# A change to a kernel

A Trainium2 kernel in Tile. Each change is traced through the code before it is run; then its result is given, and at the end why.

## The inputs

From the reference program:

~~~python
kernel_name = 'mk_gps_d1_gnn_r16_1fc262'
~~~

The reference program's inputs, by name, type and shape:

~~~text
x: float32 [3125, 256]
src: int32 [100000]
dst: int32 [100000]
L0_gnn_theta_w: float32 [256, 256]
L0_gnn_theta_b: float32 [256]
L0_gnn_phi_w: float32 [256, 256]
L0_gnn_phi_b: float32 [256]
L0_mix_w_qkv: float32 [1536, 256]
L0_mix_w_out: float32 [256, 512]
L0_mix_b_out: float32 [256]
L0_ffn_Wr: float32 [256, 8]
L0_ffn_br: float32 [8]
L0_ffn_ln_g: float32 [8, 256]
L0_ffn_ln_b: float32 [8, 256]
L0_ffn_W1: float32 [8, 256, 1024]
L0_ffn_b1: float32 [8, 1024]
L0_ffn_W2: float32 [8, 1024, 256]
L0_ffn_b2: float32 [8, 256]
~~~

## The kernel

This version passes the check below. Parts that the changes do not touch are left out, as marked.

~~~python
from contextlib import ExitStack
import concourse.bass as bass
import concourse.tile as tile
from concourse import mybir
from concourse._compat import with_exitstack
from concourse.masks import make_identity
F32 = mybir.dt.float32
BF16 = mybir.dt.bfloat16
I32 = mybir.dt.int32
I16 = mybir.dt.int16
U32 = mybir.dt.uint32
AF = mybir.ActivationFunctionType
OP = mybir.AluOpType
AX = mybir.AxisListType
PSUM = bass.MemoryType.PSUM
DRAM = bass.MemoryType.DRAM
P = 128
N = 3125
NT = 25
NP = NT * P
TAIL = N - (NT - 1) * P
D = 256
NE = 100000
T = 782
EP = P * T
HEADS, DH = 8, 64
INNER = HEADS * DH
E = 8
H = 1024
FC = H // P
SM = 4 + FC
EPS = 1e-5
NEG = -1.0e38
GROUPS = ((12, 25), (6, 12), (1, 6), (0, 1))
STEPS = (240, 161, 228, 153)
CAPS = (512, 256, 256)
G = len(GROUPS)
COL = [sum(STEPS[:g]) for g in range(G + 1)]
W = 8
WN = 5
LAG, STORED, PER_MIX = 6, 4, 6
PER_TILE = (5, 7, 4)
TICK = 1.25
ROWS = 256
KEYS = 391
KR = EP // KEYS
DUMP = NP
MAGIC = 1597463007.0
@with_exitstack
def gps_layer(ctx: ExitStack, tc: tile.TileContext, x, src, dst, thetaT, phiT, gbias, wq, wkvT,
              woT, bout, wr, br, small, w12, b2, out):
    nc = tc.nc
    keep = ctx.enter_context(tc.tile_pool(name="keep", bufs=1))
    dram = ctx.enter_context(tc.tile_pool(name="dram", bufs=1, space=DRAM))
    clock = {"now": 0.0, "edges": 0, "tasks": 0, "pe": 0.0}
    def on_pe(us):
        clock["pe"] = max(clock["pe"], clock["now"]) + us / TICK
    def row_index(ap):
        return bass.IndirectOffsetOnAxis(ap=ap, axis=0)
    issued = []
    ahead = []
    def behind(now):
        for a in now:
            for b in ahead:
                tc.add_manual_dep(a.ins, b.ins.name, mybir.DependencyInfo(
                    mybir.DependencyClass.NoSync, mybir.DependencyReason.DATA), reason="issue order")
        ahead[:] = now
        issued.extend(now)
    moved = []
    def move(queue, to, of):
        now = queue.dma_start(to, of)
        if moved:
            tc.add_manual_dep(now.ins, moved[-1].ins.name, mybir.DependencyInfo(
                mybir.DependencyClass.NoSync, mybir.DependencyReason.DATA), reason="issue order")
        moved[:] = [now]
    def gather(to, table, index):
        got = nc.gpsimd.indirect_dma_start(out=to, out_offset=None, in_=table, in_offset=row_index(index))
        behind([got])
    def scatter(*rows):
        put = []
        for table, index, of in rows:
            put.append(nc.gpsimd.indirect_dma_start(out=table, out_offset=row_index(index), in_=of, in_offset=None))
            for b in put[:-1]:
                tc.declare_no_dep(put[-1].ins, b.ins, reason="distinct rows")
        behind(put)
    b_d = dram.tile([NP, D], F32, name="b_d")
    s_d = dram.tile([EP + 1, D], F32, name="s_d")
    xs_d = [dram.tile([E * cap + 2 * P * (GROUPS[g][1] - GROUPS[g][0]), D], F32, name=f"xs_d{g}")
            for g, cap in enumerate(CAPS)]
    ys_d = [dram.tile([E * cap + 1, D], F32, name=f"ys_d{g}") for g, cap in enumerate(CAPS)]
    ident = keep.tile([P, P], F32, name="ident")
    make_identity(nc, ident)
    win = ExitStack()
    wide = win.enter_context(tc.tile_pool(name="win", bufs=WN))
    mm = win.enter_context(tc.tile_pool(name="mm", bufs=2, space=PSUM))
    early = ExitStack()
    ea = early.enter_context(tc.tile_pool(name="early", bufs=1))
    apart = keep.tile([P, P], F32, name="apart")
    nc.gpsimd.iota(apart, pattern=[[1, P]], base=0, channel_multiplier=-1, allow_small_or_imprecise_dtypes=True)
    before = keep.tile([P, P], F32, name="before")
    nc.vector.tensor_scalar(before, apart, 0.0, None, op0=OP.is_gt)
    def to_next(pool, apart):
        one_more = pool.tile([P, P], F32, name="one_more")
        nc.vector.tensor_scalar(one_more, apart, -1.0, None, op0=OP.is_equal)
        wraps = pool.tile([P, P], F32, name="wraps")
        nc.vector.tensor_scalar(wraps, apart, float(P - 1), None, op0=OP.is_equal)
        return one_more, wraps
    following = to_next(ea, apart)
    one_less = ea.tile([P, P], F32, name="one_less")
    nc.vector.tensor_scalar(one_less, apart, 1.0, None, op0=OP.is_equal)
    wraps_b = ea.tile([P, P], F32, name="wraps_b")
    nc.vector.tensor_scalar(wraps_b, apart, float(1 - P), None, op0=OP.is_equal)
    ones = keep.tile([P, P], F32, name="ones")
    nc.vector.memset(ones, 1.0)
    count = keep.tile([P, E], F32, name="count")
    nc.gpsimd.iota(count, pattern=[[1, E]], base=0, channel_multiplier=0, allow_small_or_imprecise_dtypes=True)
    one_h = keep.tile([P, 1], BF16, name="one_h")
    nc.vector.memset(one_h, 1.0)
    node = keep.tile([P, NT], F32, name="node")
    nc.gpsimd.iota(node, pattern=[[P, NT]], base=0, channel_multiplier=1, allow_small_or_imprecise_dtypes=True)
    lane = node[:, 0:1]
    eps = keep.tile([P, 1], F32, name="eps")
    nc.vector.memset(eps, EPS)
    real = keep.tile([P, 1], F32, name="real")
    nc.vector.tensor_scalar(real, lane, float(TAIL), None, op0=OP.is_lt)
    dstI = ea.tile([P, T], I32, name="dstI")
    srcI = keep.tile([P, T], I32, name="srcI")
    cut = keep.tile([P, T], F32, name="cut")
    x_sb = keep.tile([P, NT, D], F32, name="x_sb")
    SPLIT = GROUPS[0][0]
    xn_lo = keep.tile([P, SPLIT, D], F32, name="xn_lo")
    xn_hi = keep.tile([P, NT - SPLIT, D], F32, name="xn_hi")
    def xn2(i):
        return xn_lo[:, i, :] if i < SPLIT else xn_hi[:, i - SPLIT, :]
    def xnT(i, c=None):
        rows = xn2(i).rearrange("p (c k) -> p c k", c=2)
        return rows if c is None else rows[:, c, :]
    end_i = keep.tile([P, NT], I32, name="end_i")
    to_node = keep.tile([P, G, NT], F32, name="to_node")
    through = keep.tile([P, G, P], BF16, name="through")
    am_w = keep.tile([P, 2, 2 * D], F32, name="am_w")
    bias = keep.tile([1, 2 * D], F32, name="bias")
    wr_sb = keep.tile([P, 2, E], F32, name="wr_sb")
    br_sb = keep.tile([1, E], F32, name="br_sb")
    b2_sb = keep.tile([E, D], F32, name="b2_sb")
    sm = keep.tile([P, SM, E], F32, name="sm")
    table = keep.tile([P, 1], F32, name="table")
    bad = keep.tile([P, 2 * G - 1], F32, name="bad")
    share = keep.tile([P, 2, NT], F32, name="share")
    slot_i = keep.tile([P, 2, NT], I32, name="slot_i")
    from_i = keep.tile([P, 2, NT], I32, name="from_i")
    full = keep.tile([P, E], F32, name="full")
    nc.vector.memset(bad, 0.0)
    def rows_of(of, g):
        return of[P * COL[g]:P * COL[g + 1]].rearrange("(p t) -> p t", t=STEPS[g])
    x_rows = x[0:(NT - 1) * P].rearrange("(i p) d -> p i d", p=P)
    def load_x():
        nc.vector.memset(x_sb[:, NT - 1, :], 0.0)
        for i0 in range(0, NT - 1, 6):
            move(nc.sync, x_sb[:, i0:i0 + 6, :], x_rows[:, i0:i0 + 6, :])
        move(nc.sync, x_sb[0:TAIL, NT - 1, :], x[(NT - 1) * P:N])
    def moments(pool, of, n):
        st = pool.tile([P, nc.vector.BN_STATS_DIM], F32, name=f"st{n}")
        nc.vector.bn_stats(st, of)
        mv = pool.tile([P, nc.vector.BN_AGGR_DIM], F32, name=f"mv{n}")
        nc.vector.bn_aggr(mv, st)
        return mv[:, 0:1], mv[:, 1:2]
    def normalize(to, of, mean, rs):
        nc.vector.tensor_scalar(to, of, mean, rs, op0=OP.subtract, op1=OP.mult)
    def norm_stages(work, ps, i, wb=None, b_rows=None, held=None):
        mean, var = moments(work, x_sb[:, i, :], 0)
        rs = work.tile([P, 1], F32, name="rs")
# ... lines 173 to 175 left out
        xn = work.tile([P, D], F32, name="xn")
        normalize(xn, x_sb[:, i, :], mean, rs)
        tr = ps.tile([P, 2, P], F32, name="tr")
# ... lines 179 to 183 left out
        if wb is not None:
            bp = ps.tile([P, D], F32, name="bp")
# ... lines 186 to 188 left out
            if i % 5 == 0:
                held["bt"] = work.tile([P, 5, D], F32, name="bt", bufs=2)
            nc.scalar.copy(held["bt"][:, i % 5, :], bp)
            if i % 5 == 4:
                move(nc.sync, b_rows[:, i - 4:i + 1, :], held["bt"])
    def skewed(pieces, stages, also):
        pieces = list(pieces)
        for k in range(len(pieces) + max(ago for _, ago in stages)):
            for stage, ago in stages:
                if 0 <= k - ago < len(pieces):
                    next(pieces[k - ago], None)
            if k in also:
                also[k]()
    def search(pool, work, ps, flat):
        table = flat.rearrange("(r t) -> r t", t=KEYS)
        ends = work.tile([P, 2], I32, name="ends")
        with nc.allow_non_contiguous_dma(reason="one edge of each run"):
            for k in range(2):
                move(nc.sync, ends[:, k:k + 1], table[k * P:(k + 1) * P, KEYS - 1:KEYS])
        ends_f = work.tile([P, 2], F32, name="ends_f")
        nc.vector.tensor_copy(ends_f, ends)
        row = work.tile([P, NP], I16, name="row")
        nc.gpsimd.iota(row, pattern=[[1, NP]], base=0, channel_multiplier=0)
        past_p = ps.tile([P, NT, 2], F32, name="past_p")
        for k in range(2):
            past = work.tile([P, NP], BF16, name="past")
# ... lines 215 to 217 left out
        run = pool.tile([P, NT], F32, name="run")
        nc.vector.tensor_reduce(run, past_p, AX.X, OP.add)
        keys = {}
        def fetch():
            run_i = pool.tile([P, NT], I32, name="run_i")
            nc.vector.tensor_copy(run_i, run)
            for i in reversed(range(NT)):
                keys[i] = pool.tile([P, KEYS], I32, name=f"keys{i}")
                gather(keys[i], table, run_i[:, i:i + 1])
        return run, keys, fetch
    def places(pool, ps, run, keys, bound, following):
        upto = pool.tile([P, NT + 1], F32, name="upto")
        nc.vector.memset(upto[:, NT:NT + 1], 0.0)
        for i in reversed(range(NT)):
            hit = pool.tile([P, KEYS], BF16, name="hit", bufs=2)
# ... lines 233 to 236 left out
        next_p = ps.tile([P, NT], F32, name="mm")
# ... lines 238 to 240 left out
        has = pool.tile([P, NT], F32, name="has")
# ... lines 242 to 245 left out
    def borders(pool, ps, firsts, lasts, ok, following):
        n = len(firsts)
        fl = pool.tile([P, 2, n + 1], F32, name="fl")
        for g in range(n):
# ... lines 250 to 253 left out
        next_p = ps.tile([P, n], F32, name="mm")
# ... lines 255 to 257 left out
        to = pool.tile([P, n], F32, name="to")
        nc.vector.tensor_tensor(to, fl[:, 1, 0:n], next_p, OP.not_equal)
        nc.vector.tensor_scalar(to, to, ok, None, op0=OP.mult)
        valid = pool.tile([P, n], F32, name="valid")
        nc.vector.tensor_scalar(valid, fl[:, 1, 0:n], 0.0, None, op0=OP.is_ge)
        nc.vector.tensor_tensor(to, to, valid, OP.mult)
        dump = pool.tile([P, 1], F32, name="dump")
# ... lines 265 to 270 left out
        new = pool.tile([P, P], F32, name="new")
        rows = pool.tile([P, 2, P], F32, name="rows")
        for g in range(n):
            rows_p = ps.tile([P, 2, P], F32, name="mm")
# ... lines 275 to 277 left out
            if g == 0:
                nc.vector.memset(new[:, 0:1], 1.0)
            else:
                nc.vector.tensor_tensor(new[:, 0:1], rows_p[:, 0, 0:1], rows[:, 1, P - 1:P], OP.not_equal)
            rows = pool.tile([P, 2, P], F32, name="rows")
# ... lines 283 to 287 left out
    def cuts(dstI, lo, hi):
        nc.vector.tensor_tensor(cut[:, lo + 1:hi], dstI[:, lo + 1:hi], dstI[:, lo:hi - 1], OP.not_equal)
        nc.vector.tensor_scalar(cut[:, lo + 1:hi], cut[:, lo + 1:hi], NEG, None, op0=OP.mult)
    def fold(g, j, t, last):
        if last is not None:
            nc.vector.scalar_tensor_tensor(g[:, j, :], last, cut[:, t:t + 1], g[:, j, :], op0=OP.add, op1=OP.max)
        return g[:, j, :]
    def carry(pool, ps, g, last, chain, carried):
        lt_p = ps.tile([P, 2, P], F32, name="mm")
# ... lines 297 to 300 left out
        st = pool.tile([P, 2, P], F32, name="ct", bufs=2)
        for c in range(2):
            nc.vector.tensor_tensor_scan(st[:, c, :], through[:, g, :], lt_p[:, c, :],
                                         chain[0][:, c, P - 1:P] if chain else 0.0, op0=OP.add, op1=OP.max)
        chain[:] = [st]
        yield 2
        cr_p = ps.tile([P, D], F32, name="mm")
# ... lines 308 to 311 left out
        cr = pool.tile([P, D + 1], F32, name=f"cr{g}", bufs=1)
# ... lines 313 to 315 left out
    def last_rows(work, i, table):
        r1 = work.tile([P, D], F32, name="r1", bufs=4)
        gather(r1, table, end_i[:, i:i + 1])
        return r1
    def without_edges(ps, i):
        am = ps.tile([P, 2 * D], F32, name="mm")
        nc.tensor.matmul(am, ones[0:1, :], bias, start=True, stop=False)
        for c in range(2):
            nc.tensor.matmul(am, xnT(i, c), am_w[:, c, :], start=False, stop=False)
        nc.tensor.matmul(am[:, D:2 * D], ident, x_sb[:, i, :], start=False, stop=True)
        on_pe(3.1)
        yield 3
        nc.scalar.copy(xn2(i), am[:, 0:D])
        nc.scalar.copy(x_sb[:, i, :], am[:, D:2 * D])
    def roots(work, v):
        y = work.tile([P, 2], F32, name="root")
        nc.vector.tensor_scalar(y.bitcast(I32), v.bitcast(I32), -0.5, MAGIC, op0=OP.mult, op1=OP.add)
        nc.vector.tensor_scalar(v, v, -0.5, None, op0=OP.mult)
        for _ in range(3):
            t = work.tile([P, 2], F32, name="root_t")
            nc.vector.tensor_mul(t, y, y)
            nc.vector.tensor_mul(t, t, v)
            nc.vector.scalar_tensor_tensor(y, t, 1.5, y, op0=OP.add, op1=OP.mult)
        return y
    def token_tile(work, ps, i, r1, slices, carried, top, top_i, newton=False, then=None):
        xi = x_sb[:, i, :]
        at_once = then is not None
        def after(ticks):
            return min(ticks, 1) if at_once else ticks
        picks = []
        for g in slices:
            picks.append(work.tile([P, P], F32, name="oh", bufs=G))
            nc.vector.tensor_scalar(picks[-1], apart, to_node[:, g, i:i + 1], None, op0=OP.is_equal)
        yield after(3)
        while slices[-1] not in carried:
            yield 1
        r2 = ps.tile([P, D + 1], F32, name="am")
        for k, g in enumerate(slices):
            nc.tensor.matmul(r2, picks[k], carried[g], start=(k == 0), stop=(k == len(slices) - 1))
        on_pe(0.65 * len(slices))
        yield after(3)
        none = work.tile([P, 1], F32, name="none")
# ... lines 358 to 364 left out
        rs = work.tile([P, 2], F32, name="rs1")
# ... lines 366 to 368 left out
        if newton:
            rs = roots(work, rs)
            yield 1
        else:
            nc.scalar.activation(rs, rs, AF.Sqrt)
            yield after(4)
            nc.vector.reciprocal(rs, rs)
        off = work.tile([P, 1], F32, name="off")
        nc.vector.scalar_tensor_tensor(off, mean, -1.0, rs[:, 0:1], op0=OP.mult, op1=OP.mult)
        xt = work.tile([P, D], F32, name="xt")
        nc.scalar.activation(xt, xi, AF.Identity, bias=off, scale=rs[:, 0:1])
        if then:
            nc.scalar.activation(table, eps, AF.Gelu)
            both = work.tile([P, 1], F32, name="both")
            nc.vector.tensor_mul(both, rs[:, 0:1], rs[:, 1:2])
            normalize(xn2(i), xi, mean, both)
            then()
        else:
            nc.scalar.activation(xn2(i), xt, AF.Copy, scale=rs[:, 1:2])
        yield after(3)
        tr = ps.tile([P, 2, P], F32, name="mm")
# ... lines 390 to 393 left out
        xtT = work.tile([P, 2, P], F32, name="xtT", bufs=1)
        nc.scalar.copy(xtT, tr)
        yield after(2)
        lg = ps.tile([P, E], F32, name="mm")
        nc.tensor.matmul(lg, ones[0:1, :], br_sb, start=True, stop=False)
        for c in range(2):
            nc.tensor.matmul(lg, xtT[:, c, :], wr_sb[:, c, :], start=False, stop=(c == 1))
        on_pe(0.5)
        yield after(4)
        nc.vector.max(top, lg)
        nc.vector.max_index(top_i, top, lg)
    def shares(ro, i0, i1, top, top_i, made):
        nt = i1 - i0
        s0, s1 = share[:, 0, i0:i1], share[:, 1, i0:i1]
        nc.vector.tensor_sub(s1, top[:, :, 0], top[:, :, 1])
        nc.scalar.activation(s1, s1, AF.Tanh, scale=0.5)
        which = ro.tile([P, nt, 2], F32, name="which")
        nc.vector.tensor_copy(which, top_i[:, :, 0:2])
        pick = ro.tile([P, 2, nt, E], F32, name="pick")
        for k in range(2):
            nc.vector.tensor_tensor(pick[:, k], which[:, :, k:k + 1].to_broadcast([P, nt, E]),
                                    count[:, None, :].to_broadcast([P, nt, E]), OP.is_equal)
        made.append(pick)
        yield 3
        nc.vector.tensor_scalar(s0, s1, 0.5, 0.5, op0=OP.mult, op1=OP.add)
        nc.vector.tensor_scalar(s1, s1, -0.5, 0.5, op0=OP.mult, op1=OP.add)
    def slots(ro, ps, g, half, i0, i1, pick, taken):
        first, cap = GROUPS[g][0], CAPS[g]
        of_group = (GROUPS[g][1] - first) * P
        nt = i1 - i0
        took = ro.tile([P, nt, E], F32, name="took")
        nc.vector.tensor_add(took, pick[:, 0], pick[:, 1])
        if i1 == NT:
            nc.vector.tensor_scalar(took[:, nt - 1, :], took[:, nt - 1, :], real, None, op0=OP.mult)
        cnt_p = ps.tile([P, 2, nt, E], F32, name="mm")
        nc.tensor.matmul(cnt_p[:, 0], before, took, start=True, stop=True)
        nc.tensor.matmul(cnt_p[:, 1], ones, took, start=True, stop=True)
        goes_on = ro.tile([P, E, nt], F32, name="goes_on")
        nc.vector.memset(goes_on, 1.0)
        nc.vector.memset(goes_on[:, :, 0:1], 0.0)
        yield 3
        tot = ro.tile([P, E, nt], F32, name="tot")
        nc.vector.tensor_copy(tot, cnt_p[:, 1].rearrange("p i e -> p e i"))
        upto = ro.tile([P, E, nt], F32, name="upto_e")
        if taken:
            nc.vector.tensor_copy(upto[:, :, 0], tot[:, :, 0])
            nc.vector.tensor_add(tot[:, :, 0], tot[:, :, 0], taken[-1])
        all_in = ro.tile([P, E, nt], F32, name=f"all_in{half}")
        nc.vector.tensor_tensor_scan(all_in.rearrange("p e i -> p (e i)"), goes_on.rearrange("p e i -> p (e i)"),
                                     tot.rearrange("p e i -> p (e i)"), 0.0, op0=OP.mult, op1=OP.add)
        if taken:
            nc.vector.tensor_copy(tot[:, :, 0], upto[:, :, 0])
        taken.append(all_in[:, :, nt - 1])
        nc.vector.tensor_sub(upto, all_in, tot)
        rank = ro.tile([P, nt, E], F32, name="rank")
        nc.vector.tensor_tensor(rank, cnt_p[:, 0], upto.rearrange("p e i -> p i e"), OP.add)
        over = ro.tile([P, nt, E], F32, name="over")
        nc.vector.tensor_scalar(over, rank, float(cap), None, op0=OP.is_ge)
        lost = ro.tile([P, nt, E], F32, name="lost")
        nc.vector.tensor_tensor(lost, over, took, OP.mult)
        nc.vector.tensor_reduce(bad[:, 1 + 2 * g + half:2 + 2 * g + half], lost.rearrange("p i e -> p (i e)"), AX.X, OP.add)
        yield 1
        base = ro.tile([P, E], F32, name="base")
        nc.vector.tensor_scalar(base, count, float(cap), None, op0=OP.mult)
        nc.vector.tensor_tensor(rank, rank, base[:, None, :].to_broadcast([P, nt, E]), OP.add)
        dump = ro.tile([P, nt], F32, name="dump2")
        nc.vector.tensor_scalar(dump, node[:, i0:i1], float(E * cap - first * P), None, op0=OP.add)
        away = ro.tile([P, nt, E], F32, name="away")
        nc.vector.tensor_tensor(away, dump[:, :, None].to_broadcast([P, nt, E]), rank, OP.subtract)
        nc.vector.tensor_tensor(away, away, over, OP.mult)
        nc.vector.tensor_tensor(rank, rank, away, OP.add)
        yield 1
        mine = ro.tile([P, 2, nt, E], F32, name="mine")
        nc.vector.tensor_tensor(mine, pick, rank[:, None, :, :].to_broadcast([P, 2, nt, E]), OP.mult)
        slot_f = ro.tile([P, 2, nt], F32, name="slot_f")
        nc.vector.tensor_reduce(slot_f, mine, AX.X, OP.add)
        nc.vector.tensor_scalar(from_i[:, :, i0:i1], slot_f, float(E * cap), None, op0=OP.min)
        out2 = ro.tile([P, nt], F32, name="out2")
        nc.vector.tensor_scalar(out2, slot_f[:, 1, :], float(E * cap), float(of_group), op0=OP.is_ge, op1=OP.mult)
        nc.vector.tensor_tensor(slot_f[:, 1, :], slot_f[:, 1, :], out2, OP.add)
        nc.vector.tensor_copy(slot_i[:, :, i0:i1], slot_f)
    def rows_in(i):
        return P if i < NT - 1 else TAIL
    HALF = FC * D
    def first_of(w):
        return w.rearrange("p (c f k) -> p c f k", c=2, f=FC)
    def second_of(w):
        return w.rearrange("p (f d) -> p f d", f=FC)
    def load_w(pool, e, queue):
        w = pool.tile([P, 2 * HALF], F32, name="w")
        move(queue, w, w12[e])
        return first_of(w[:, 0:HALF]), second_of(w[:, HALF:2 * HALF])
    class Units:
        def __init__(self, ps, act, n, whole=False):
            self.ps, self.act, self.n, self.behind, self.whole = ps, act, n, None, whole
        def run(self, e, w1t, xe, w2t, done, between):
            n = self.n
            hT = []
            for f in range(FC):
                hp = self.ps.tile([P, ROWS], F32, name="hp")
                for c in range(2):
                    nc.tensor.matmul(hp[:, 0:n], w1t[:, c, f, :], xe[:, c, 0:n], start=(c == 0), stop=(c == 1))
                hT.append(self.act.tile([P, ROWS], F32, name="hT", bufs=14))
                nc.scalar.activation(hT[f][:, 0:n], hp[:, 0:n], AF.Gelu, bias=sm[:, 4 + f, e:e + 1])
                on_pe(n / P * 0.43)
                self.second(f)
                if f in between:
                    between[f]()
                yield
            self.second(FC)
            self.behind = [hT, w2t, done, {}]
        def second(self, f):
            if self.behind is None:
                return
            hT, w2t, done, yp = self.behind
            ns = self.n // P
            per = FC * ns // FC
            if f and f * per % FC == 0:
                done(f * per // FC - 1, yp[f * per // FC - 1])
            if f == FC:
                return
            for k in range(f * per, (f + 1) * per):
                r, q = k // FC, k % FC
                if q == 0:
                    yp[r] = self.ps.tile([P, D], F32, name="yp")
                nc.tensor.matmul(yp[r], hT[q][:, r * P:(r + 1) * P], w2t[:, q, :], start=(q == 0),
                                 stop=(q == FC - 1 and self.whole))
            on_pe(per * 0.43)
        def last(self):
            for f in range(FC + 1):
                self.second(f)
                yield
    def room(least=0.25):
        return max(least, clock["pe"] - clock["now"] - 2)
    class Stream:
        def __init__(self, wts, act, ps):
            self.wts, self.act, self.ps = wts, act, ps
            self.lots, self.through, self.open = [], set(), True
            self.held = {}
        def add(self, g):
            self.lots += [(g, e, h) for e in range(E) for h in range(CAPS[g] // ROWS)]
        def two(self, what, v):
            g, e, h = self.lots[2 * v]
            one = CAPS[g] == 2 * ROWS
            rows = what[g][e * CAPS[g]:e * CAPS[g] + 2 * ROWS]
            return rows.rearrange("(k p s) d -> p k s d", p=P, k=1 if one else 2)
        def at(self, to):
            return xn_hi[:, 4 * to:4 * to + 4, :]
        def as_two(self, rows, v):
            return rows.rearrange("p (k s) d -> p k s d", k=1 if CAPS[self.lots[2 * v][0]] == 2 * ROWS else 2)
        def rows(self, v):
            if 2 * v < len(self.lots) and ("xs", v) not in self.held:
                xs = self.held["xs", v] = self.at(v % 2)
                move(nc.scalar, self.as_two(xs, v), self.two(xs_d, v))
        def turn(self, u):
            if ("xs", u // 2) in self.held and ("tr", u) not in self.held:
                tr = self.held["tr", u] = self.ps.tile([P, 2, ROWS], F32, name="trf", bufs=1)
                for c in range(2):
                    for r in range(ROWS // P):
                        nc.tensor.transpose(tr[:, c, r * P:(r + 1) * P],
                                            self.held["xs", u // 2][:, u % 2 * 2 + r, c * P:(c + 1) * P], ident)
                on_pe(ROWS / P * 0.6)
        def scaled(self, u):
            if ("tr", u) in self.held and ("xe", u) not in self.held:
                e = self.lots[u][1]
                xe = self.held["xe", u] = self.act.tile([P, 2, ROWS], F32, name="xe")
                for c in range(2):
                    nc.scalar.activation(xe[:, c, :], self.held["tr", u][:, c, :], AF.Identity,
                                         bias=sm[:, 2 + c, e:e + 1], scale=sm[:, c, e:e + 1])
        def next_w(self, q):
            self.held["w", q] = load_w(self.wts, q % E, nc.scalar)
        def go(self):
            units = Units(self.ps, self.act, ROWS)
            u, q = 0, -1
            for k in range(3):
                self.next_w(k)
            while True:
                if u == len(self.lots):
                    for _ in units.last():
                        yield room()
                    units.behind = None
                    if not self.open:
                        break
                    while u == len(self.lots):
                        yield 1
                if ("xe", u) not in self.held:
                    self.rows(u // 2)
                    yield 8
                    self.turn(u)
                    yield 2
                    self.scaled(u)
                    yield 2
                g, e, h = self.lots[u]
                v = u // 2
                if u % 2 == 0:
                    ys = self.at(2) if v % 2 else self.act.tile([P, 4, D], F32, name="ys", bufs=1)
                def done(r, yp, u=u, ys=ys):
                    g, e, h = self.lots[u]
                    nc.tensor.matmul(yp, ident[0:E, e:e + 1].to_broadcast([E, P]), b2_sb, start=False, stop=True)
                    nc.scalar.copy(ys[:, u % 2 * 2 + r, :], yp)
                    if u % 2 and r:
                        move(nc.scalar, self.two(ys_d, u // 2), self.as_two(ys, u // 2))
                        if u + 1 == len(self.lots) or self.lots[u + 1][0] != g:
                            self.through.add(g)
                between = {4: lambda: self.turn(u + 1), 6: lambda: self.scaled(u + 1)}
                if u % 2 == 0:
                    between[1] = lambda: self.rows(v + 1)
                if h == 0:
                    q += 1
                    if q:
                        between[7] = lambda: self.next_w(q + 2)
                w1t, w2t = self.held["w", q]
                for _ in units.run(e, w1t, self.held["xe", u], w2t, done, between):
                    yield room()
                u += 1
            self.next_w(q + 3)
            for e in range(3):
                dense_w[e] = self.held["w", q + 1 + e]
            nc.scalar.activation(table, eps, AF.Sqrt)
            dense_half(3, 1, xn_hi[:, 0:FC, :].rearrange("p i d -> p (i d)"))
    def spread(pool, i, pick):
        by = pool.tile([P, 2, E], F32, name="by", bufs=1)
        for k in range(2):
            nc.vector.tensor_scalar(by[:, k, :], pick[:, k, 0, :], share[:, k, i:i + 1], None, op0=OP.mult)
        nc.vector.tensor_add(full, by[:, 0, :], by[:, 1, :])
    def dense_tile(act, ps, mm, i, shared, w, next_w):
        tr = mm.tile([P, 2, P], F32, name="mm")
        for c in range(2):
            nc.tensor.transpose(tr[:, c, :], xn2(i)[:, c * P:(c + 1) * P], ident)
        xT = act.tile([P, 2, P], F32, name="xT", bufs=1)
        nc.vector.tensor_copy(xT, tr)
        held = {}
        yield 1
        def scaled(e):
            if e < E:
                held["xe", e] = act.tile([P, 2, ROWS], F32, name="xe")
                for c in range(2):
                    nc.vector.tensor_scalar(held["xe", e][:, c, 0:P], xT[:, c, :], sm[:, c, e:e + 1],
                                            sm[:, 2 + c, e:e + 1], op0=OP.mult, op1=OP.add)
        scaled(0)
        o = act.tile([P, D], F32, name="o", bufs=1)
        def second_bias():
            bt_p = mm.tile([E, P], F32, name="mm")
            nc.tensor.transpose(bt_p, full, ident)
            bt = act.tile([E, P], F32, name="bt", bufs=1)
            nc.vector.tensor_copy(bt, bt_p)
            held["bt"] = bt
        def add_bias():
            bb = mm.tile([P, D], F32, name="mm")
            nc.tensor.matmul(bb, held["bt"], b2_sb, start=True, stop=True)
            nc.vector.tensor_add(x_sb[:, i, :], x_sb[:, i, :], bb)
        units = Units(ps, act, P, True)
        for e in range(E):
            def done(r, yp, e=e):
                if e == 0:
                    nc.vector.tensor_scalar(o, yp, full[:, 0:1], None, op0=OP.mult)
                else:
                    nc.vector.scalar_tensor_tensor(o, yp, full[:, e:e + 1], o, op0=OP.mult, op1=OP.add)
            between = {1: lambda e=e: scaled(e + 1)}
            if e == 1:
                between.update({3: second_bias, 5: add_bias})
            if e:
                between[7] = lambda e=e: next_w(e - 1)
            while e == 1 and not shared:
                yield 1
            for _ in units.run(e, w[e][0], held["xe", e], w[e][1], done, between):
                yield 1
        nc.vector.tensor_add(o, o, x_sb[:, i, :])
        for _ in units.last():
            yield 1
        n = rows_in(i)
        move(nc.sync, out[i * P:i * P + n, :], o[0:n])
    def all_of(steps):
        for _ in steps:
            pass
    ET = mybir.EngineType
    by_hand = ExitStack()
    by_hand.enter_context(tc.manual_schedule(engines={ET.PE, ET.DVE, ET.Activation, ET.SP}))
    first = ExitStack()
    work = first.enter_context(tc.tile_pool(name="first", bufs=3))
    once = first.enter_context(tc.tile_pool(name="once", bufs=1))
    ps1 = first.enter_context(tc.tile_pool(name="first_p", bufs=2, space=PSUM))
    ps0 = first.enter_context(tc.tile_pool(name="past_p", bufs=1, space=PSUM))
    wb = once.tile([P, 2, D], F32, name="wb")
    move(nc.scalar, am_w[:, :, 0:D], thetaT.rearrange("(c p) o -> p c o", p=P))
    move(nc.scalar, wb, phiT.rearrange("(c p) o -> p c o", p=P))
    run, keys, run_keys = search(ea, once, ps0, dst)
    load_x()
    nc.vector.tensor_sub(wb, wb, am_w[:, :, 0:D])
    for g in range(G):
        move(nc.sync, srcI[:, COL[g]:COL[g + 1]], rows_of(src, g))
        move(nc.sync, dstI[:, COL[g]:COL[g + 1]], rows_of(dst, g))
    b_rows = b_d.rearrange("(i p) d -> p i d", p=P)
    b_held = {}
    skewed((norm_stages(work, ps1, i, wb, b_rows, b_held) for i in range(NT)), ((4, 5), (3, 4), (2, 3), (1, 2), (0, 0)), {8: run_keys})
    first.close()
    ea = early.enter_context(tc.tile_pool(name="early2", bufs=1))
    wkv = ea.tile([P, 2, 2 * INNER], F32, name="wkv")
    move(nc.scalar, wkv, wkvT.rearrange("(c p) e -> p c e", p=P))
    mixp = early.enter_context(tc.tile_pool(name="mix", bufs=2))
    p1 = early.enter_context(tc.tile_pool(name="p1", bufs=1, space=PSUM))
    p2 = early.enter_context(tc.tile_pool(name="p2", bufs=2, space=PSUM))
    wq_sb = ea.tile([P, INNER // P, D], F32, name="wq_sb")
    wo_sb = ea.tile([P, INNER // P, D], F32, name="wo_sb")
    ok = ea.tile([P, 1], F32, name="ok")
    cuts(dstI, 0, STEPS[0])
    def loads():
        am_b = ea.tile([1, 3 * D], F32, name="am_b")
        move(nc.scalar, am_b[:, 0:D], bout)
        move(nc.scalar, am_b[:, D:3 * D], gbias)
        move(nc.scalar, wr_sb, wr.rearrange("(c p) e -> p c e", p=P))
        move(nc.scalar, br_sb, br)
        move(nc.scalar, b2_sb, b2)
        move(nc.scalar, sm, small)
        low = ea.tile([1, D], F32, name="low")
        nc.vector.memset(low, NEG)
        zero = ea.tile([P, 1, D], F32, name="zero")
# ... lines 711 to 713 left out
        nc.vector.tensor_copy(bias[:, D:2 * D], am_b[:, 0:D])
        move(nc.scalar, wq_sb, wq.rearrange("(r p) d -> p r d", p=P))
        move(nc.scalar, wo_sb, woT.rearrange("(r p) o -> p r o", p=P))
        yield 10
        move(nc.scalar, s_d[0:1, :], low)
        for g, cap in enumerate(CAPS):
            move(nc.scalar, ys_d[g][E * cap:E * cap + 1, :], zero[0:1, 0, :])
            fill = xs_d[g][0:E * cap].rearrange("(e p t) d -> e p t d", p=P, e=E)
            for e in range(E):
                yield 6
                move(nc.scalar, fill[e], zero.to_broadcast([P, cap // P, D]))
    def order():
        for g in range(1, G):
            cuts(dstI, COL[g], COL[g + 1])
            yield 1
        fl = ea.tile([P, 2, G + 1], F32, name="fl")
# ... lines 730 to 734 left out
        prev_p = mm.tile([P, G], F32, name="mm")
        nc.tensor.matmul(prev_p, one_less, fl[:, 1, 1:G + 1], start=True, stop=False)
        nc.tensor.matmul(prev_p, wraps_b, fl[:, 1, 0:G], start=False, stop=True)
        rises = ea.tile([P, T - 1], BF16, name="rises")
# ... lines 739 to 742 left out
        flag = ea.tile([P, 2 * G], F32, name="flag")
# ... lines 744 to 748 left out
        rise = ea.tile([P, 1], F32, name="rise")
# ... lines 750 to 752 left out
        all_p = mm.tile([P, 1], F32, name="mm")
# ... lines 754 to 762 left out
    dots_p = p1.tile([P, 4, P], F32, name="dots_p")
    def mixer_weights():
        wm = ea.tile([P, 2 * 2 * HEADS], F32, name="wm")
        wkv_h = wkv.rearrange("p c (h e) -> p (c h) e", e=DH)
        nc.vector.tensor_reduce(wm, wkv_h, AX.X, OP.add)
        nc.vector.tensor_scalar(wm, wm, 1.0 / DH, None, op0=OP.mult)
        nc.vector.tensor_tensor(wkv_h, wkv_h, wm[:, :, None].to_broadcast([P, 4 * HEADS, DH]), OP.subtract)
    def mixer(i):
        kv = p2.tile([P, 2, INNER], F32, name="kv")
# ... lines 772 to 776 left out
        sq = mixp.tile([P, 2 * HEADS, DH], F32, name="sq")
        nc.scalar.activation(sq, kv.rearrange("p k (h e) -> p (k h) e", e=DH), AF.Square)
        vn = mixp.tile([P, INNER], F32, name="vn")
        nc.scalar.copy(vn, kv[:, 1, :])
        yield 3
        var = mixp.tile([P, 2 * HEADS], F32, name="var")
        nc.vector.tensor_reduce(var, sq, AX.X, OP.add)
        yield 2
        rs = mixp.tile([P, 2 * HEADS], F32, name="rsk")
# ... lines 786 to 788 left out
        both = mixp.tile([P, HEADS], F32, name="both")
        nc.vector.tensor_mul(both, rs[:, 0:HEADS], rs[:, HEADS:2 * HEADS])
        kn = mixp.tile([P, HEADS, DH], F32, name="kn")
# ... lines 792 to 795 left out
        for r in range(4):
            nc.tensor.matmul(dots_p[:, r, :], vn[:, r * P:(r + 1) * P], knf[:, r * P:(r + 1) * P],
                             start=(i == 0 and r == 0), stop=(i == NT - 1), skip_group_check=True)
    def mixer_product():
        yield 6
        dt = ea.tile([P, 4, P], F32, name="dt")
# ... lines 802 to 806 left out
        gs = ea.tile([P, 4, D], F32, name="gs")
        for r in range(4):
            gp = mm.tile([P, D], F32, name="mm")
# ... lines 810 to 812 left out
        for c in range(2):
            mp = mm.tile([P, D], F32, name="mm")
# ... lines 815 to 819 left out
    def start(task, at=None):
        clock["tasks"] += 1
        tasks.append([clock["now"] if at is None else at, clock["tasks"], task])
    def tick():
        while True:
            due = [t for t in tasks if t[0] <= clock["now"]]
            if not due:
                return
            one = min(due)
            before_it = len(issued)
            wait = next(one[2], None)
            if wait is None:
                tasks.remove(one)
            else:
                one[0] += wait
            clock["now"] += len(issued) - before_it
    late = ExitStack()
    at_hand = {}
    chain = []
    def open_late():
        early.close()
        for name, n in (("tok", 2), ("route", 1), ("wts", 3), ("act", 2)):
            at_hand[name] = late.enter_context(tc.tile_pool(name=name, bufs=n))
        at_hand["ffp"] = late.enter_context(tc.tile_pool(name="ffp", bufs=2, space=PSUM))
        at_hand["amp"] = late.enter_context(tc.tile_pool(name="amp", bufs=1, space=PSUM))
        at_hand["ffn"] = Stream(at_hand["wts"], at_hand["act"], at_hand["ffp"])
        start(at_hand["ffn"].go())
    class Both:
        def tile(self, shape, dt, name):
            return (at_hand["amp"] if name == "am" else mm).tile(shape, dt, name=name)
# ... lines 850 to 852 left out
    def routed_tile(i, *args, **also):
        yield from token_tile(at_hand["tok"], both_ps, i, *args, **also)
        routed.add(i)
    def dispatch(g, half, i0, i1, top, top_i, taken):
        ro = at_hand["route"]
        while not all(i in routed for i in range(i0, i1)) or len(taken) < half:
            yield 1
        yield 1
        made = []
        at = i0 - GROUPS[g][0]
        rest = shares(ro, i0, i1, top[:, at:at + i1 - i0, :], top_i[:, at:at + i1 - i0, :], made)
        start(rest, clock["now"] + next(rest))
        yield from slots(ro, mm, g, half, i0, i1, made[0], taken)
        yield 3 if g == G - 2 else 6
        put = []
        for i in range(i0, i1):
            n = rows_in(i)
            for k in range(2):
                put.append((xs_d[g][:], slot_i[0:n, k, i:i + 1], xn2(i)[0:n]))
        scatter(*put)
    def group(g):
        i0, i1 = GROUPS[g]
        ro = at_hand["route"]
        top = ro.tile([P, i1 - i0, E], F32, name="top")
        top_i = ro.tile([P, i1 - i0, E], U32, name="top_i")
        rows = s_d[0:1 + P * COL[g + 1], :]
        slices = range(g + 1)
        while g == G - 1 and g - 1 not in at_hand["ffn"].through:
            yield 0.5
        start(carry(at_hand["tok"], mm, g, clock["last"], chain, carried))
        yield STORED if g < G - 1 else STORED - 1
        if g == G - 1:
            shared = []
            dense = dense_tile(at_hand["act"], at_hand["ffp"], mm, 0, shared, dense_w, next_dense)
            start(routed_tile(0, last_rows(at_hand["tok"], 0, rows), slices, carried, top[:, 0, :], top_i[:, 0, :],
                              then=lambda: start(dense)))
            while 0 not in routed:
                yield 1
            made = []
            yield from shares(ro, 0, 1, top, top_i, made)
            spread(at_hand["act"], 0, made[0])
            shared.append(True)
            return
        taken = []
        half = (i0 + i1 + 1) // 2
        waiting = [dispatch(g, 0, i0, half, top, top_i, taken), dispatch(g, 1, half, i1, top, top_i, taken)]
# ... lines 899 to 904 left out
        if g == 0:
            start(rest_without_edges())
        while any(t[2] is one for t in tasks for one in waiting):
            yield 1
        yield 5
# ... lines 910 to 915 left out
    odd = keep.tile([1, 1], I32, name="odd")
    def verdict():
        sum_p = mm.tile([1, 2 * G - 1], F32, name="mm")
        nc.tensor.matmul(sum_p, ones[:, 0:1], bad, start=True, stop=True)
        yield 4
        odd_f = keep.tile([1, 1], F32, name="odd_f")
        nc.vector.tensor_reduce(odd_f, sum_p, AX.X, OP.add)
        nc.vector.tensor_copy(odd, odd_f)
    def rest_without_edges():
        for i in (*range(6, 12), *range(1, 6), 0):
            start(without_edges(mm, i))
            yield 4
    dense_w = {}
    def dense_half(e, k, to):
        move(nc.sync, to, w12[e, :, k * HALF:(k + 1) * HALF])
        dense_w.setdefault(e, []).append((first_of, second_of)[k](to))
    def next_dense(e):
        if e < 3:
            dense_w[e + 5] = load_w(at_hand["wts"], e + 5, nc.sync)
    def combine(g, i, nt):
        y = wide.tile([P, W, D], F32, name="g")
# ... lines 937 to 947 left out
        n = rows_in(i)
        to = out[i * P:i * P + n] if nt == 1 else out[i * P:(i + nt) * P].rearrange("(t p) d -> p t d", p=P)
        move(nc.sync, to, rows[1][0:n, 0, :] if nt == 1 else rows[1])
    def combines(g):
        i0, i1 = GROUPS[g]
        whole = i1 - (i1 == NT)
        for i in range(i0, whole, W // 2):
            nt = min(W // 2, whole - i)
            start(combine(g, i, nt))
            yield 2 * nt
        if i1 == NT:
            start(combine(g, NT - 1, 1))
            yield 2
    def finale():
        for g in range(G - 1):
            while g not in at_hand["ffn"].through:
                yield 1
            yield from combines(g)
            if g == 0:
                for k in range(2):
                    dense_half(4, k, wide.tile([P, HALF], F32, name="g"))
    def starts(g):
        most = STEPS[g] - 6
        n = -(-most // W)
        at = [most * k // n for k in range(n + 1)] + [most + 4, STEPS[g]]
        return [(a, b - a) for a, b in zip(at, at[1:])]
    def folding():
        for g in range(G):
            last = None
            rows = s_d[1 + P * COL[g]:1 + P * COL[g + 1], :].rearrange("(p t) d -> p t d", t=STEPS[g])
            for w, (t0, n) in enumerate(starts(g)):
                for j in range(n):
                    while clock["edges"] < min(COL[g] + t0 + j + LAG, T):
                        yield 1
                    last = fold(wins[g, w], j, COL[g] + t0 + j, last)
                move(nc.sync, rows[:, t0:t0 + n, :], wins[g, w][:, 0:n, :])
            clock["last"] = last
            if g == 0:
# ... lines 986 to 1005 left out
    for g in range(G):
        for w, (t0, n) in enumerate(starts(g)):
            wins[g, w] = wide.tile([P, W, D], F32, name="g")
# ... lines 1009 to 1014 left out
    start(finale())
    while tasks:
        clock["now"] += 1
        clock["edges"] += 1
# ... lines 1019 to 1024 left out
    with tc.If(wrong > 0), tc.tile_pool(name="general", bufs=1) as ge:
        flat_d = dram.tile([EP], I32, name="flat_d")
        dstI = ge.tile([P, T], I32, name="dstI")
        with tc.tile_pool(name="sort", bufs=1) as so, tc.tile_pool(name="sort_w", bufs=2) as sw, \
                tc.tile_pool(name="sort_p", bufs=1, space=PSUM) as ps:
            LOW = 64
            rec = so.tile([P, T, 2], I32, name="rec")
            raw = so.tile([P, T], I32, name="raw")
            nc.sync.dma_start(raw, dst.rearrange("(p t) -> p t", p=P))
            nc.vector.tensor_scalar(rec[:, :, 0], raw, -1.0, float(N - 1), op0=OP.mult, op1=OP.add)
            raw = so.tile([P, T], I32, name="raw")
            nc.sync.dma_start(raw, src.rearrange("(p t) -> p t", p=P))
            nc.vector.tensor_copy(rec[:, :, 1], raw)
            digit = so.tile([P, T], I32, name="digit")
            key = so.tile([P, T], F32, name="key")
            all1 = so.tile([P, T], F32, name="all1")
            nc.vector.memset(all1, 1.0)
            pos = so.tile([P, T], F32, name="pos")
            posI = so.tile([P, T], I32, name="posI")
            num = so.tile([P, LOW], F32, name="num")
            for step in range(2):
                if step == 0:
                    nc.vector.tensor_scalar(digit, rec[:, :, 0], LOW - 1, None, op0=OP.bitwise_and)
                    kinds = LOW
                else:
                    nc.vector.tensor_scalar(digit, rec[:, :, 0], 6, None, op0=OP.logical_shift_right)
                    kinds = NP // LOW
                nc.vector.tensor_copy(key, digit)
                for v in range(kinds):
                    eq = sw.tile([P, T], F32, name="eq")
                    nc.vector.tensor_scalar(eq, key, float(v), None, op0=OP.is_equal)
                    nc.vector.tensor_reduce(num[:, v:v + 1], eq, AX.X, OP.add)
                pre_p = ps.tile([P, LOW], F32, name="pre_p")
                nc.tensor.matmul(pre_p[:, 0:kinds], before, num[:, 0:kinds], start=True, stop=True)
                tot_p = ps.tile([P, LOW], F32, name="tot_p")
                nc.tensor.matmul(tot_p[:, 0:kinds], ones, num[:, 0:kinds], start=True, stop=True)
                tot = sw.tile([P, LOW], F32, name="tot")
                nc.vector.tensor_copy(tot[:, 0:kinds], tot_p[:, 0:kinds])
                base = sw.tile([P, LOW], F32, name="base")
# ... lines 1064 to 1069 left out
                for v in range(kinds):
                    eq = sw.tile([P, T], F32, name="eq")
                    nc.vector.tensor_scalar(eq, key, float(v), None, op0=OP.is_equal)
                    run_ = sw.tile([P, T], F32, name="run")
# ... lines 1074 to 1077 left out
                rec_d = dram.tile([EP, 2], I32, name=f"rec_d{step}")
# ... lines 1079 to 1085 left out
        with tc.tile_pool(name="again", bufs=1) as ag, tc.tile_pool(name="again_w", bufs=2) as aw, \
                tc.tile_pool(name="again_mm", bufs=2, space=PSUM) as ps, \
                tc.tile_pool(name="again_p", bufs=1, space=PSUM) as ps1:
# ... lines 1089 to 1092 left out
            yes = ag.tile([P, 1], F32, name="yes")
# ... lines 1094 to 1101 left out
            for t0 in range(0, T, W):
                n = min(W, T - t0)
                g = aw.tile([P, W, D], F32, name="g")
# ... lines 1105 to 1111 left out
        with tc.tile_pool(name="all", bufs=2) as al, tc.tile_pool(name="all_w", bufs=2) as aw, \
                tc.tile_pool(name="all_p", bufs=2, space=PSUM) as ps, \
                tc.tile_pool(name="all_mm", bufs=1, space=PSUM) as pm:
            for i in range(NT):
                top = al.tile([P, 1, E], F32, name="top")
                top_i = al.tile([P, 1, E], U32, name="top_i")
# ... lines 1118 to 1120 left out
                w = {}
                def next_w(e):
                    if e + 2 < E:
                        w[e + 2] = load_w(aw, e + 2, nc.sync)
                for e in range(-2, 0):
                    next_w(e)
                spread(al, i, made[0])
                all_of(dense_tile(al, ps, pm, i, made, w, next_w))
def kernel(x, src, dst, L0_gnn_theta_w, L0_gnn_theta_b, L0_gnn_phi_w, L0_gnn_phi_b, L0_mix_w_qkv,
           L0_mix_w_out, L0_mix_b_out, L0_ffn_Wr, L0_ffn_br, L0_ffn_ln_g, L0_ffn_ln_b, L0_ffn_W1,
# ... lines 1131 to 1139 left out
    arrays = {
# ... lines 1141 to 1152 left out
        "small": small,
        "w12": np.concatenate([a(L0_ffn_W1).reshape(E, 2, P, H).transpose(0, 2, 1, 3).reshape(E, P, 2 * H),
                               a(L0_ffn_W2).reshape(E, FC, P, D).transpose(0, 2, 1, 3).reshape(E, P, FC * D)], axis=2),
        "b2": a(L0_ffn_b2),
# ... lines 1157 to 1159 left out
    args = [nc.dram_tensor(k, v.shape, mybir.dt.from_np(v.dtype), kind="ExternalInput").ap()
            for k, v in arrays.items()]
    args.append(nc.dram_tensor("out", (N, D), F32, kind="ExternalOutput").ap())
# ... lines 1163 to 1166 left out
~~~

## The check

Each version is built for the chip and then run in the instruction-level simulator with its race detector on. The run must end, and the outputs must be finite and agree with the reference within bounds. A version can fail by a data race, a semaphore race, a deadlock, NaN or inf, wrong values, a read of memory that it has not written, or a refusal by the build. The simulator fills memory that was never written with NaN and refuses most reads of bytes that still belong to an earlier tile. Tile gives a tile its slot at its first write; tiles of one tag take their slots in the order in which the code first writes them, while other ready work may be reordered; a deadlock over slots is found when the kernel is built. The race detector takes semaphore waits and drains, with what follows from them, as order. Queue order serves between TensorE's matmuls and transposes, except in the row-tile case below; on another engine it does not order a compute instruction's write after an earlier compute instruction's read, whatever the distance. It also counts as data races, when nothing orders them, two engines on one PSUM bank and 32-partition quadrant, reads included; two matmuls from different row tiles of one tiling mode into one bank and quadrant; and two Pool instructions in which different Q7 cores both read or both write the same 16 partitions, the cores being counted from each operand's start partition. A wait on an engine's compute instruction covers its earlier compute instructions. Most reads of SBUF or PSUM bytes last written under another tensor's name are refused, padding included.

## Change 1, to the kernel above

~~~diff
--- before.py
+++ after.py
@@ -479,9 +479,14 @@
         return w.rearrange("p (c f k) -> p c f k", c=2, f=FC)
     def second_of(w):
         return w.rearrange("p (f d) -> p f d", f=FC)
-    def load_w(pool, e, queue):
+    def load_w(pool, e, queue, parts=None):
         w = pool.tile([P, 2 * HALF], F32, name="w")
-        move(queue, w, w12[e])
+        if parts is None:
+            move(queue, w, w12[e])
+        else:
+            for k in range(0, 2 * HALF, HALF // 2):
+                part = slice(k, k + HALF // 2)
+                parts.append(lambda part=part: move(queue, w[:, part], w12[e, :, part]))
         return first_of(w[:, 0:HALF]), second_of(w[:, HALF:2 * HALF])
     class Units:
         def __init__(self, ps, act, n, whole=False):
@@ -530,6 +535,7 @@
             self.wts, self.act, self.ps = wts, act, ps
             self.lots, self.through, self.open = [], set(), True
             self.held = {}
+            self.parts = []
         def add(self, g):
             self.lots += [(g, e, h) for e in range(E) for h in range(CAPS[g] // ROWS)]
         def two(self, what, v):
@@ -560,8 +566,11 @@
                 for c in range(2):
                     nc.scalar.activation(xe[:, c, :], self.held["tr", u][:, c, :], AF.Identity,
                                          bias=sm[:, 2 + c, e:e + 1], scale=sm[:, c, e:e + 1])
-        def next_w(self, q):
-            self.held["w", q] = load_w(self.wts, q % E, nc.scalar)
+        def next_w(self, q, parts=None):
+            self.held["w", q] = load_w(self.wts, q % E, nc.scalar, parts)
+        def part(self):
+            if self.parts:
+                self.parts.pop(0)()
         def go(self):
             units = Units(self.ps, self.act, ROWS)
             u, q = 0, -1
@@ -601,7 +610,10 @@
                 if h == 0:
                     q += 1
                     if q:
-                        between[7] = lambda: self.next_w(q + 2)
+                        self.next_w(q + 2, self.parts)
+                at_step = dict(between)
+                for f in (1, 3, 5, 7):
+                    between[f] = lambda f=f: ((f > 6 or len(self.parts) > 2) and self.part(), at_step.get(f, int)())
                 w1t, w2t = self.held["w", q]
                 for _ in units.run(e, w1t, self.held["xe", u], w2t, done, between):
                     yield room()
~~~

### Trace

1. The diff, in its order.
 - `load_w` gains `parts=None`. With a list, it calls `pool.tile` (tag `w`, shape [128, 4096] F32) but writes nothing, and appends closures that each move one column slice.
 - `Stream.__init__` gains the plain list `self.parts`.
 - `Stream.next_w` passes `parts` on; `part()` pops and runs the first closure.
 - In `go`, the load for weight q+2 moves from `between[7]` to before `units.run`, as closures. Steps f = 1, 3, 5, 7 then call `part()` under a condition, followed by whatever `between` held there.
 - Touched: tag `w` of pool `wts` (3 slots), the ACT DMA queue, and the instruction order around `hp`, `hT` and `yp`. No PSUM tag, no shape and no hand-written semaphore is new.

2. Slices. HALF = FC * D = 8 * 256 = 2048. `range(0, 2 * HALF, HALF // 2)` gives k = 0, 1024, 2048, 3072, so there are four parts. Parts 0 and 1 cover W1 and parts 2 and 3 cover W2. `part=part` binds the slice; `w` and `e` are locals of that call. Source `w12[e, :, part]` and target `w[:, part]` are both [128, 1024] F32 on an HWDGE queue with no cast. The operands are legal.

3. Closures in `go`. `at_step = dict(between)` is made before the overwrite, but the lambda reads `at_step` when called; the call falls inside the same unit's `units.run`, so the binding is right. Keys 4 and 6 stay `turn` and `scaled`, and key 1 still runs `rows(v + 1)` on even u. Where no entry exists, `int()` does nothing.

4. Which slot does a new weight take? The opening `for k in range(3)` writes weights 0, 1 and 2 whole. CAPS[0] = 512, so group 0 has two units per expert: u = 0, 1 for weight 0 and u = 2, 3 for weight 1. At u = 0, q becomes 0 and `if q:` skips the load. At u = 2, q becomes 1 and `self.next_w(3, self.parts)` makes weight 3. Three slots of one tag are held by weights 0, 1 and 2, so the first write of weight 3 needs the slot of weight 0.

5. When is weight 0 last read? After u = 1, `self.behind = [hT, w2t, done, {}]` keeps weight 0's `w2t`. During u = 2, `self.second(f)` consumes it: ns = 2, per = 8 * 2 // 8 = 2, so f = 0 issues k = 0, 1, f = 1 issues k = 2, 3, and f = 7 issues k = 14, 15. The last read of weight 0 is therefore the matmul of `second(7)` in u = 2. The old code called `next_w` in `between[7]`, which runs after `self.second(f)` of f = 7, so every reader preceded the new write.

6. Where does the new write fall? In u = 2 the list has 4 entries.
 - f = 1: 4 > 2, so part 0 is moved and 3 remain.
 - f = 3: 3 > 2, so part 1 is moved and 2 remain.
 - f = 5: 2 is not greater than 2, so nothing is moved.
 - f = 7: `f > 6`, so part 2 is moved and 1 remains.
 
 The first write of weight 3 is thus issued on the ACT queue at f = 1, while `second(2)` to `second(7)` have still to read weight 0.

7. Could the early write be harmless because part 0 covers only W1 columns, which weight 0's readers have finished with? A slot belongs to a whole tile: it is given at the tile's first write and comes free only when every accessor of the old tile has run. The W2 reads in `second(2..7)` are accessors of the same tile `w`. Disjoint columns do not release it, so the part 0 DMA must wait for the PE matmuls of f = 7.

8. Can that wait be met? `by_hand` sets `manual_schedule` for PE, DVE, Activation and SP. SP's printed work here is DMA, which indicates that DMA issue is part of the fixed order. The Trainium skill's DMA page says that a DMA engine does not wait on semaphores: the wait sits on the issuing sequencer before dispatch. ACT therefore stops at part 0.
 - ACT order in u = 2: gelu 0, gelu 1, DMA part 0 (needs `second(7)`), then gelu 2, gelu 3 and so on.
 - PE order: hp 0, `second(0)`, hp 1, `second(1)`, hp 2, `second(2)`, hp 3, `second(3)`, hp 4, ... `second(7)`.
 - `hp` comes from `ffp` with two slots. hp 2 reuses the slot that gelu 0 read and hp 3 that of gelu 1, and both gelus precede the DMA. hp 4 needs the slot read by gelu 2, and gelu 2 stands behind the DMA.

 So DMA part 0 waits for `second(7)`, which follows hp 4 on PE. hp 4 waits for gelu 2, and gelu 2 follows DMA part 0 on ACT. The cycle closes.

9. Could another order break the cycle? With PE and ACT held in code order, no other ready work can pass. The `move` edges only tie later DMAs behind this one. The copy in `done(0)`, called from `second(4)`, also stands on ACT after the stuck DMA. The cycle is one over slots, found at build time.

10. Leftover parts at the end, independent of step 8. In group 0 the h = 1 unit pops the fourth part at f = 7, so the list empties for q = 1 to 7. CAPS[1] and CAPS[2] are 256, one unit per expert. At q = 8 the list goes 4, 3, 2, 2, 1. At q = 9 it starts at 5 and goes 4, 3, 2, 1. The pattern holds to q = 23, leaving one closure: columns 3072 to 4095 of weight 25. After `break`, `self.next_w(q + 3)` loads weight 26 whole, and no line runs the remaining closure.
 `dense_w[e] = self.held["w", q + 1 + e]` makes weight 25 `dense_w[1]`, whose W2 columns `dense_tile` reads. A quarter of that tile is never written: a second fault, reached only if the program runs that far.

11. Space. `wts` still has three slots of 16 KiB per partition, so there is no growth.

12. Weighing. Two faults follow from printed lines. The slot cycle at u = 2 holds on every schedule that keeps the code order of PE and ACT, and is met while the build schedules. The unwritten quarter of weight 25 would be met only later, in the simulator. The forecast is that the build stops on a deadlock between the first weight part on ACT, the `hp` slots and `second(7)` on PE.

Verdict before the run: it deadlocks (chance of passing: 3 in 100).

### Result

The version deadlocked.

~~~text
DeadlockException: Deadlock detected!
Tile g_4419 (needed by I-4422, InstDMACopy from kernel.py::77) is waiting for a slot of tag 'g' (without tag= or offset=, a tile's tag is its name) of pool 'win' (bufs=5); all of that tag's slots are held by g_4024, g_4102, g_4183, g_4272, g_4348.
Tile w_4075 (needed by I-4099, InstDMACopy from kernel.py::71) is waiting for a slot of tag 'w' (without tag= or offset=, a tile's tag is its name) of pool 'wts' (bufs=3); all of that tag's slots are held by w_2729, w_2731, w_2733.
Tile hp_4133 (needed by I-4134, InstMatmult from kernel.py::500) is waiting for a slot of tag 'hp' (without tag= or offset=, a tile's tag is its name) of pool 'ffp' (bufs=2); all of that tag's slots are held by hp_4106, hp_4117.
If the tiles on a line above must be live at the same time, raise bufs= for their tag or give some of them another tag.
  line 1175, in kernel: with tile.TileContext(nc) as tc:
~~~

## Trying a fix

Step 8 found it: `w_4075` is weight 3, whose part 0 (I-4099) waits while `w_2729`, `w_2731`, `w_2733` hold the slots; `hp_4133` (I-4134) waits behind it over `hp_4106`, `hp_4117`. `g_4419` is likely a consequence. The early `self.next_w` must return to step 7; step 10's leftover needs flushing.

~~~diff
--- before.py
+++ after.py
@@ -611,12 +611,14 @@
                     q += 1
                     if q:
-                        self.next_w(q + 2, self.parts)
+                        between[7] = lambda: self.next_w(q + 2, self.parts)
                 at_step = dict(between)
                 for f in (1, 3, 5, 7):
-                    between[f] = lambda f=f: ((f > 6 or len(self.parts) > 2) and self.part(), at_step.get(f, int)())
+                    between[f] = lambda f=f: (at_step.get(f, int)(), self.part())
                 w1t, w2t = self.held["w", q]
                 for _ in units.run(e, w1t, self.held["xe", u], w2t, done, between):
                     yield room()
                 u += 1
+            while self.parts:
+                self.part()
             self.next_w(q + 3)
             for e in range(3):
~~~

Part 0 now follows `second(7)`, where the whole load stood, so no reader of the old weight is behind it. Steps 1, 3 and 5 of the next unit move the other three, before that weight is used and before a new list is made. After the last unit three parts remain, and the new loop issues them. Slots and bytes stay as they were. The remaining risk is the larger number of DMAs in the issue-order chain, which seems small. Chance of passing: 88 in 100.

The patched version passed the check.

The run confirms that the patch cures the cycle; the patched version was not run on a chip. It gives up the start before f = 7 but keeps the four-part load, spread over two units. That `g_4419` was a consequence rested on left-out lines, and the pass fits it. The run tested `while self.parts:` only together with the rest, so it does not prove that step 10's fault was real.

## Why change 1 failed

The deciding rule is that a slot is given at a tile's first write and freed only after all accessors of the old tile. Its first half comes from the check's statement; the message bears out the second. Before the change, `between[7]` protected these lines: it called `next_w` after `self.second(f)` of f = 7, so in code order every matmul on the old weight stood ahead of the load, and none of them needed work queued behind it on ACT.

On a chip. The build stops while the instructions are being ordered, so no program exists and nothing reaches a chip.

The trace in hindsight. Steps 4 to 8 decided it and hold. The message settles two doubts: step 7's claim that disjoint columns do not free a slot, and step 8's inference, read from the `by_hand` line, that ACT keeps DMA issue in the fixed order. The three `hp` tiles named fit hp 2, 3 and 4. Step 10's second fault was not shown by a run, since the build stopped first. By the printed lines the patched version lacks it: `while self.parts:` issues the three parts that are left before `self.next_w(q + 3)`.

To carry over. When a load into a rotating tag is split and started earlier under a manual schedule, check that no access of the tile whose slot the first part takes depends on work that stands behind that part on its queue, whichever columns are touched. Issuing the first part after the last read, as the patch does, is one way to ensure this. Count also that every deferred part is issued before its columns are read.
